# A change to a kernel

A Trainium2 kernel in raw Bass. Each change is traced through the code before it is run; then its result is given, and at the end why.

## The inputs

From the reference program:

~~~python
kernel_name = 'mk_dlrm_tower_d1_rec_r8_42eb0e'
~~~

The reference program's inputs, by name, type and shape:

~~~text
dense_ctx: float32 [512, 16]
ids: int32 [512, 39]
tbl_0: float32 [125000, 16]
tbl_1: float32 [12500, 16]
tbl_2: float32 [1250, 16]
tbl_3: float32 [1000, 16]
tbl_4: float32 [1250, 16]
tbl_5: float32 [1000, 16]
tbl_6: float32 [125000, 16]
tbl_7: float32 [1250, 16]
tbl_8: float32 [1250, 16]
tbl_9: float32 [125000, 16]
tbl_10: float32 [125000, 16]
tbl_11: float32 [12500, 16]
tbl_12: float32 [1250, 16]
tbl_13: float32 [125000, 16]
tbl_14: float32 [1000, 16]
tbl_15: float32 [125000, 16]
tbl_16: float32 [1250, 16]
tbl_17: float32 [1000, 16]
tbl_18: float32 [1250, 16]
tbl_19: float32 [1250, 16]
tbl_20: float32 [1000, 16]
tbl_21: float32 [1250, 16]
tbl_22: float32 [1000, 16]
tbl_23: float32 [125000, 16]
tbl_24: float32 [125000, 16]
tbl_25: float32 [1250, 16]
tbl_26: float32 [1250, 16]
tbl_27: float32 [125000, 16]
tbl_28: float32 [1000, 16]
tbl_29: float32 [125000, 16]
tbl_30: float32 [1250, 16]
tbl_31: float32 [1000, 16]
tbl_32: float32 [1250, 16]
tbl_33: float32 [1000, 16]
tbl_34: float32 [1250, 16]
tbl_35: float32 [125000, 16]
tbl_36: float32 [125000, 16]
tbl_37: float32 [1250, 16]
tbl_38: float32 [1250, 16]
W_top1: float32 [272, 512]
b_top1: float32 [512]
W_top2: float32 [512, 256]
b_top2: float32 [256]
W_top3: float32 [256, 1]
L0_rec_W0: float32 [1, 1521, 128]
L0_rec_W1: float32 [1, 4992, 128]
~~~

## The kernel

This version passes the check below. Parts that the changes do not touch are left out, as marked.

~~~python
from contextlib import ExitStack
import concourse.bass as bass
from concourse import mybir
F32 = mybir.dt.float32
BF16 = mybir.dt.bfloat16
F16 = mybir.dt.float16
F32R = mybir.dt.float32r
I32 = mybir.dt.int32
U8 = mybir.dt.uint8
ACT = mybir.ActivationFunctionType
ALU = mybir.AluOpType
B, M, D = 512, 39, 16
H = 128
CH = 128
NCH = B // CH
BB = 32
NB = CH // BB
GB = 8
NG = BB // GB
COLS = BB * D
P3 = 3 * M
PAIRS = M * (M + 1) // 2
NT = -(-PAIRS // 128)
FULL = NT - 1
LEFT = PAIRS - 128 * FULL
ROWS = [128] * FULL + [96]
DVE_ROUNDS = (1, 3, 5)
ACT_TO = [n - sum(m < n for m in DVE_ROUNDS) for n in range(NT + 1)]
DVE_TO = [n - ACT_TO[n] for n in range(NT + 1)]
LAG = 2
LAG1 = 4
G_AT = (3, 4, 6)
MO = M + 1
GC = MO * GB
SPREAD = 16 * GB
K = NCH * NB
TILES = NT * K
RING = 4
RING2 = 8
HOT = 5
DENSE, F1, F2 = 16, 512, 256
M1, M2 = F1 // 128, F2 // 128
SP = 125
VOCAB = [125000, 12500, 1250, 1000, 1250, 1000, 125000, 1250, 1250, 125000, 125000, 12500, 1250, 125000, 1000, 125000,
         1250, 1000, 1250, 1250, 1000, 1250, 1000, 125000, 125000, 1250, 1250, 125000, 1000, 125000, 1250, 1000, 1250,
         1000, 1250, 125000, 125000, 1250, 1250]
ORDER = [f for v in (1250, 1000) for f in range(M) if VOCAB[f] == v] + [f for f in range(M) if VOCAB[f] > 1250]
SETS = [(0, 8, 10), (8, 8, 10), (16, 9, 8)]
NS = 25
LOOKED = (3, 1, 1, 0)
def build_tower(nc, ids, tables, pair_w_a, pair_w_b, touches, select, w1, w_top1, w_dense, b_top1, w_top2, b_top2, w_top3,
                dense_t, ident_b, ident_f, small_ids, row_ids, small_tables, y):
    with ExitStack() as ctx:
        def sb(name, shape, dt=F32):
            return ctx.enter_context(nc.sbuf_tensor(name, shape, dt))
        def bank(name):
            return ctx.enter_context(nc.psum_tensor(name, [128, 512], F32))
        def sem(name):
            return ctx.enter_context(nc.semaphore(name))
# ... lines 60 to 79 left out
        emb = sb("emb", [128, NCH * M * D])
        rest = sb("rest", [128, M * D])
        parts = sb("parts", [128, D, 3, M], BF16)
        x3 = sb("x3", [P3, 2, NB * NG, D, GB], BF16)
        xs = sb("xs", [128, 2, 2, NG, MO], F32R)
        xblk = sb("xblk", [128, 2, 2, NG, GB, MO], F32R)
        with ExitStack() as early:
            def sb_early(name, shape, dt=F32):
                return early.enter_context(nc.sbuf_tensor(name, shape, dt))
# ... lines 89 to 103 left out
        prod_lo = sb("prod_lo", [128, RING2, COLS], F32R)
        g_sb = sb("g_sb", [128, 2, MO, CH])
        x1h = sb("x1h", [H, COLS])
        x1_hi = sb("x1_hi", [128, NG * H], F32R)
        x1_lo = sb("x1_lo", [128, NG * H], F32R)
        z2 = sb("z2", [128, CH])
        h1 = sb("h1", [128, M1, CH])
        h2 = sb("h2", [128, M2, CH])
# ... lines 112 to 116 left out
        x1_turn_bank = bank("x1_turn_bank")
        g_bank = [bank("g_bank0"), bank("g_bank1")]
        misc_bank = bank("misc_bank")
# ... lines 120 to 151 left out
        x3_a = sem("x3_a")
# ... lines 153 to 159 left out
        touched = sem("touched")
        pair_w_done = sem("pair_w_done")
        pair_w_split = sem("pair_w_split")
        xs_ones = sem("xs_ones")
        xt_done = sem("xt_done")
        xs_hi_done = sem("xs_hi_done")
        xs_lo_done = sem("xs_lo_done")
        xblk_zero = sem("xblk_zero")
        xblk_done = [sem("xblk_done0"), sem("xblk_done1")]
        l1_done = sem("l1_done")
        later_spread = sem("later_spread")
        later_ids_ok = sem("later_ids_ok")
        later_hot_done = sem("later_hot_done")
        later_row = sem("later_row")
        x1_kept = sem("x1_kept")
        x1_turned = sem("x1_turned")
        x1_rounded = sem("x1_rounded")
        x1_done = sem("x1_done")
        g_mm = sem("g_mm")
        g_act = sem("g_act")
        g_dve = sem("g_dve")
# ... lines 181 to 189 left out
        def wait(eng, s, value):
            if value > 0:
                eng.wait_ge(s, value)
        def upper(ap):
            return ap.bitcast(BF16).rearrange("p (n two) -> p n two", two=2)[:, :, 1]
        def by_d(ap):
            return ap.rearrange("p (i d) -> p d i", d=D)
        def low_bytes(ap):
            return ap.rearrange("p f r d -> p (f r d)").bitcast(U8).rearrange(
                "p (n d four) -> p n four d", d=D, four=4)[:, :, 0:2, :]
        def pieces(c):
            return c + 2
        def id_banks(n):
            return -(-(SETS[n][0] + SETS[n][1]) // 4)
        def first_gathered(c):
            return (0, 8, 16, NS)[LOOKED[c]]
        def lookups(c):
            return sum(LOOKED[:c + 1])
        def gathers(c):
            return 16 * (M - first_gathered(c))
        def block_rows(k):
            return x3[:, k // NB % 2, k % NB * NG:(k % NB + 1) * NG, :, :].rearrange("p g d b -> p (g d b)")
        def hi(n):
            return prod_hi[0:ROWS[n % NT], n % RING2, :]
        def lo(n):
            return prod_lo[:, n % RING2, :] if n % NT < FULL else prod_hi[32:64, n % RING2, :]
        def g_cols(k, g):
            b0 = (k % NB) * BB + g * GB
            return g_sb[:, k // NB % 2, :, b0:b0 + GB]
        block = ctx.enter_context(nc.Block())
        @block.sync
        def _(sp):
            def spread(k):
                sp.wait_ge(xs_lo_done, k + 1)
                wait(sp, g_mm, NG * (k - 1))
                for b in range(GB):
                    sp.dma_start(xblk[b::GB, k % 2, :, :, b, :].rearrange("p q g i -> p (q g) i").bitcast(F32),
                                 xs[b::GB, k % 2, :, :, :].rearrange("p q g i -> p (q g) i").bitcast(F32)
                                 ).then_inc(xblk_done[k % 2], 16)
            sp.dma_start(ids_sb[:, :], ids).then_inc(ids_in, 16)
            sp.dma_start(ids_i[:, :], small_ids).then_inc(ids_t_in, 16)
            sp.dma_start(eye_f[:, :], ident_f[0:NS, 0:NS]).then_inc(eye_in, 16)
            sp.dma_start(row_id[:, :, :], row_ids).then_inc(row_id_in, 16)
            for n, (f0, w, rows) in enumerate(SETS):
                by_p = small_tables[n].rearrange("f (p r) d -> p f (r d)", p=SP)
                for at in (slice(0, 112), slice(112, SP)):
                    sp.dma_start(tab[n][at, :, :, :], by_p[at]).then_inc(tab_in[n], 16)
            sp.dma_start(idb[:, :], ident_b).then_inc(small_in, 16)
            sp.wait_ge(onehot_done, 14)
            sp.dma_start(wa[:, :, :], pair_w_a).then_inc(pair_w_in, 16)
            sp.dma_start(wb[:, :, :], pair_w_b).then_inc(pair_w_in, 16)
            sp.dma_start(touch[:, :, :], touches).then_inc(pair_w_in, 16)
            sp.dma_start(sel[:, :, :], select).then_inc(small_in, 16)
            sp.wait_ge(gathered[0], gathers(0))
            sp.dma_start(idf[:, :], ident_f).then_inc(idf_in, 16)
            sp.wait_ge(xs_ones, 1)
            for k in range(K):
                if k < 2:
                    sp.wait_ge(xblk_zero, 2 + k)
                spread(k)
                if k == 0:
                    sp.wait_ge(touched, 1)
                    sp.wait_ge(looked_up, len(SETS))
                    sp.wait_ge(pair_w_sum, 1)
                    sp.dma_start(w1_sb[:, :, :], w1.rearrange("(i j) h -> j i h", i=M)).then_inc(w1_in, 16)
                if k == 1:
                    sp.dma_start(wt1[:, :, :], w_top1.rearrange("(k p) n -> p k n", p=128)).then_inc(mlp_in, 16)
                    sp.dma_start(wtd[:, :], w_dense).then_inc(mlp_in, 16)
                    sp.dma_start(bt1[:, :], b_top1).then_inc(mlp_in, 16)
                if k == 2:
                    sp.dma_start(wt2[:, :, :], w_top2.rearrange("(k p) n -> p k n", p=128)).then_inc(mlp_in, 16)
                    sp.dma_start(bt2[:, :], b_top2).then_inc(mlp_in, 16)
                    sp.dma_start(wt3[:, :], w_top3).then_inc(mlp_in, 16)
                    sp.dma_start(dense_sb[:, :], dense_t).then_inc(mlp_in, 16)
            sp.wait_ge(y_kept, NCH)
            sp.dma_start(y, y_sb[:, :]).then_inc(y_out, 16)
            sp.wait_ge(y_out, 16)
        @block.gpsimd
        def _(pool):
            pool.wait_ge(ids_in, 16)
            for c in range(NCH):
                for f in range(first_gathered(c), M):
                    at = (c * M + f) * D
                    pool.indirect_dma_start(
                        out=emb[:, at:at + D], out_offset=None, in_=tables[f],
                        in_offset=bass.IndirectOffsetOnAxis(ap=ids_sb[:, c * M + f:c * M + f + 1], axis=0),
                    ).then_inc(gathered[c], 16)
        @block.tensor
        def _(pe):
            def turn(c, half, to):
                pe.wait_ge(split_first_done, pieces(c))
                pe.wait_ge(split_mid, pieces(c))
                pe.wait_ge(split_done, pieces(c))
                out = to[0:P3, :].bitcast(BF16).rearrange("p (d b) -> p d b", b=CH)
                for d in range(D // 2):
                    mm = pe.transpose(out[:, d, :], parts[:, half * D // 2 + d, :, :].rearrange("b q i -> b (q i)"),
                                      idb[:, :])
                mm.then_inc(turned, 1)
            def select_pair(n):
                k, t = divmod(n, NT)
                if n % (NT * NB) == 0:
                    pe.wait_ge(x3_a, k // NB + 1)
                    pe.wait_ge(x3_b, k // NB + 1)
                wait(pe, sq_done, n - 1)
                pe.matmul(pair_bank[n % 2][0:ROWS[t], :], sel[:, t, 0:ROWS[t]], block_rows(k),
                          start=True, stop=True).then_inc(pair_sel, 1)
            def turn_x(k):
                wait(pe, xs_lo_done, k)
                pe.wait_ge(x3_b, k // NB + 1)
                for g in range(NG):
                    mm = pe.matmul(misc_bank[:, g * MO:g * MO + M], block_rows(k)[:, g * H:(g + 1) * H],
                                   sel[:, 0, 0:M], start=True, stop=True)
                mm.then_inc(xt_done, 1)
            def layer1(n):
                k, t = divmod(n, NT)
                pe.wait_ge(lo_done, n + 1)
                if t == 0:
                    wait(pe, x1_kept, k)
                p = slice(0, ROWS[t])
                mm = pe.matmul(x1_bank[:, :], pair_w_hi[p, t, :], hi(n), start=(t == 0), stop=(t == FULL))
                if t < FULL:
                    pe.matmul(x1_bank[:, :], pair_w_hi[p, t, :], lo(n), start=False, stop=False)
                    mm = pe.matmul(x1_bank[:, :], pair_w_lo[p, t, :], hi(n), start=False, stop=False)
                mm.then_inc(l1_done, 1)
            def turn_x1(k):
                pe.wait_ge(x1_kept, k + 1)
                wait(pe, x1_done, 2 * k)
                c, j = divmod(k, NB)
                if j == 0 and c + 1 < NCH and LOOKED[c + 1]:
                    pe.wait_ge(looked_ok, lookups(c + 1))
                for g in range(NG):
                    mm = pe.transpose(x1_turn_bank[:, g * H:(g + 1) * H], x1h[:, g * 128:(g + 1) * 128], idf[:, :])
                mm.then_inc(x1_turned, 1)
            def contract_d(k, g):
                if g == 0:
                    pe.wait_ge(x1_rounded, k + 1)
                    pe.wait_ge(xblk_done[k % 2], SPREAD * (k // 2 + 1))
                wait(pe, g_dve if g % 2 else g_act, 2 * k + g // 2)
                out = g_bank[g % 2][:, 0:GC]
                units = slice(g * H, (g + 1) * H)
                b_hi, b_lo = (xblk[:, k % 2, q, g, :, :].rearrange("p b i -> p (b i)") for q in range(2))
                pe.matmul(out, x1_hi[:, units], b_hi, start=True, stop=False)
                pe.matmul(out, x1_hi[:, units], b_lo, start=False, stop=False)
                if g % (NG // 2) == 0:
                    pe.wait_ge(x1_done, 2 * k + g // (NG // 2) + 1)
                pe.matmul(out, x1_lo[:, units], b_hi, start=False, stop=True).then_inc(g_mm, 1)
            def look_up_later(c, r0, r1):
                for r in range(r0, r1):
                    pe.wait_ge(later_hot_done, 10 * (c - 1) + r + 1)
                    for f in range(8):
                        mm = pe.matmul(x1_turn_bank[:, f * 3 * D:(f + 1) * 3 * D], later_hot[:, r % HOT, f, :],
                                       tab_parts0[:, f, r, :, :], start=(r == 0 and f == 0), stop=(r == 9 and f == 7))
                    mm.then_inc(later_row, 1)
            def layer2(c, i0, i1):
                if i0 == 0:
                    pe.wait_ge(g_act, 2 * NB * (c + 1))
                    pe.wait_ge(g_dve, 2 * NB * (c + 1))
                    wait(pe, y_kept, c)
                for i in range(i0, i1):
                    mm = pe.matmul(turn_bank[:, 0:CH], w1_sb[:, i, :], g_sb[:, c % 2, i, :], start=(i == 0), stop=(i == M - 1))
                if i1 == M:
                    mm.then_inc(z2_mm, 1)
            def columns(banks, m):
                return banks[m][:, m * CH:(m + 1) * CH]
            def h1_part(c, m, part, last=False):
                cols = slice(m * 128, (m + 1) * 128)
                w, rows = ((wtd[:, cols], dense_sb[:, c * CH:(c + 1) * CH]), (wt1[:, 0, cols], g_sb[:, c % 2, M, :]),
                           (wt1[:, 1, cols], z2[:, :]))[part]
                return pe.matmul(columns(h1_banks[last], m), w, rows, start=(part == 0), stop=(part == 2))
            def mlp1(c):
                pe.wait_ge(z2_done, c + 1)
                for m in range(M1):
                    for part in range(3):
                        mm = h1_part(c, m, part)
                    mm.then_inc(h1_mm, 1)
            def last_mlp1():
                for m in range(M1):
                    h1_part(NCH - 1, m, 1, True)
                pe.wait_ge(z2_done, NCH)
                for m in range(M1):
                    h1_part(NCH - 1, m, 2, True).then_inc(h1_mm, 1)
            def mlp2(c, last=False):
                if not last:
                    pe.wait_ge(h1_done, M1 * (c + 1))
                for m in range(M2):
                    for q in range(M1):
                        if last and m == 0:
                            pe.wait_ge(h1_done, M1 * c + q + 1)
                        mm = pe.matmul(columns(h2_banks[last], m), wt2[:, q, m * 128:(m + 1) * 128], h1[:, q, :],
                                       start=(q == 0), stop=(q == M1 - 1))
                    mm.then_inc(h2_mm, 1)
            def mlp3(c, last=False):
                if not last:
                    pe.wait_ge(h2_done, M2 * (c + 1))
                for q in range(M2):
                    if last:
                        pe.wait_ge(h2_done, M2 * c + q + 1)
                    mm = pe.matmul(y_bank[last][0:1, 0:CH], wt3[:, q:q + 1], h2[:, q, :], start=(q == 0),
                                   stop=(q == M2 - 1))
                mm.then_inc(y_mm, 1)
            def step(n):
                c, j, t = n // (NT * NB), n // NT % NB, n % NT
                m = n - LAG1
                k, u = divmod(m, NT)
                if n < TILES:
                    select_pair(n)
                if u == 0 and k >= 2:
                    contract_d(k - 2, 3)
                if m >= 0:
                    layer1(m)
                if t == 0 and n < TILES:
                    turn_x(n // NT)
                if u == 0 and k >= 1:
                    turn_x1(k - 1)
                if u in G_AT and k >= 1:
                    contract_d(k - 1, G_AT.index(u))
                if n >= TILES:
                    return
                if j == 1 and t < 3 and c + 1 < NCH and LOOKED[c + 1]:
                    if t == 0:
                        wait(pe, x1_done, 2 * NB * c)
                    look_up_later(c + 1, (0, 5, 7)[t], (5, 7, 10)[t])
                if j == 2 and c >= 1:
                    layer2(c - 1, 3 * t, 3 * t + 3)
                if j == 3 and c >= 1 and t < 6:
                    layer2(c - 1, 21 + 3 * t, 24 + 3 * t)
                if j == 3 and c + 1 < NCH and t == 2:
                    pe.wait_ge(xs_lo_done, n // NT + 1)
                    turn(c + 1, 0, misc_bank)
                if j == 3 and c + 1 < NCH and t == 4:
                    pe.wait_ge(x3_a, c + 2)
                    turn(c + 1, 1, misc_bank)
                if j == 0 and c >= 2 and t == 2:
                    mlp1(c - 2)
                if j == 0 and c >= 2 and t == 6:
                    mlp2(c - 2)
                if j == 1 and c >= 2 and t == 3:
                    mlp3(c - 2)
# ... lines 428 to 475 left out
            mlp1(NCH - 2)
            step(TILES + 2)
            step(TILES + 3)
            contract_d(K - 2, 3)
            mlp2(NCH - 2)
            turn_x1(K - 1)
            mlp3(NCH - 2)
            pe.wait_ge(xs_lo_done, K)
            for m in range(M1):
                h1_part(NCH - 1, m, 0, True)
            for g in range(NG):
                contract_d(K - 1, g)
            layer2(NCH - 1, 0, M)
            last_mlp1()
            mlp2(NCH - 1, True)
            mlp3(NCH - 1, True)
        @block.vector
        def _(dve):
            def split_rest(c, f0=0, f1=M):
                fields = slice(f0 * D, f1 * D)
                if LOOKED[c]:
                    dve.wait_ge(words_done, lookups(c) - (f1 < M))
                if f1 == M:
                    dve.wait_ge(gathered[c], gathers(c))
                wait(dve, split_mid, pieces(c - 1) if c else 0)
                x = emb[:, c * M * D + f0 * D:c * M * D + f1 * D]
                dve.tensor_tensor(rest[:, fields], x, upper(x), ALU.subtract).then_inc(split_left, 1)
            def split_lo(c, f0=0, f1=M):
                fields = slice(f0 * D, f1 * D)
                dve.wait_ge(split_left, pieces(c) - (f1 < M))
                wait(dve, turned, 2 * c)
                dve.tensor_tensor(parts[:, :, 2, f0:f1], by_d(rest[:, fields]), by_d(upper(rest[:, fields])),
                                  ALU.subtract).then_inc(split_done, 1)
            def one_hot(n):
                f0, w, rows = SETS[n]
                dve.wait_ge(small_ids_ok, n + 1)
                for r in range(rows):
                    dve.tensor_scalar(onehot[n][:, r, :, :].rearrange("p w b -> p (w b)"),
                                      small_ids_h[:, f0 * CH:(f0 + w) * CH], row_id[:, n, r:r + 1], None,
                                      ALU.is_equal).then_inc(onehot_done, 1)
            def words(n, c=0):
                f0, w, _ = SETS[n]
                done = lookups(c - 1) + n + 1 if c else n + 1
                dve.wait_ge(looked_ok, done)
                low, words_in = (later_low[:, :], later_looked) if c else (low_word[:, f0 * D:(f0 + w) * D],
                                                                           looked[:, f0:f0 + w, :, :])
                dve.scalar_tensor_tensor(low.rearrange("b (f d) -> b f d", d=D), words_in[:, :, 2, :], 256.0,
                                         words_in[:, :, 1, :], ALU.mult, ALU.add).then_inc(low_ok, 1)
                dve.wait_ge(low_ok, done)
                at = (c * M + f0) * D
                dve.tensor_tensor(emb[:, at:at + w * D].bitcast(I32).rearrange("b (f d) -> b f d", d=D),
                                  words_in[:, :, 0, :].bitcast(I32), low.rearrange("b (f d) -> b f d", d=D),
                                  ALU.bitwise_or).then_inc(words_done, 1)
            def keep_turned(c, to):
                dve.wait_ge(turned, 2 * c + 1)
                dve.tensor_copy(x3[:, c % 2, :, 0:D // 2, :].rearrange("p g d b -> p d g b"),
                                to[0:P3, :].bitcast(BF16).rearrange("p (d g b) -> p d g b", g=NB * NG, b=GB)).then_inc(x3_a, 1)
            def later_one_hot(c, r0, r1):
                wait(dve, later_ids_ok, 2 * c)
                for r in range(r0, r1):
                    wait(dve, later_row, 10 * (c - 1) + r + 1 - HOT)
                    dve.tensor_scalar(later_hot[:, r % HOT, :, :].rearrange("p w b -> p (w b)"),
                                      later_ids[:, c - 1, :, :].rearrange("p w b -> p (w b)"), row_id[:, 0, r:r + 1], None,
                                      ALU.is_equal).then_inc(later_hot_done, 1)
            def round_hi(n):
                k, t = divmod(n, NT)
                dve.wait_ge(sq_done, n + 1)
                wait(dve, l1_done, n + 1 - RING2)
                dve.tensor_copy(hi(n), prod[0:ROWS[t], n % RING, :]).then_inc(hi_dve, 1)
            def take_lo(n):
                k, t = divmod(n, NT)
                if t in DVE_ROUNDS:
                    dve.wait_ge(hi_dve, len(DVE_ROUNDS) * k + DVE_TO[t + 1])
                else:
                    dve.wait_ge(hi_act, (NT - len(DVE_ROUNDS)) * k + ACT_TO[t + 1])
                wait(dve, l1_done, n + 1 - RING2)
                rows = slice(0, 128) if t < FULL else slice(32, 64)
                dve.tensor_tensor(lo(n), prod[rows, n % RING, :], prod_hi[rows, n % RING2, :],
                                  ALU.subtract).then_inc(lo_done, 1)
            def tile(n):
                if n < TILES + 1 and (n - 1) % NT in DVE_ROUNDS:
                    round_hi(n - 1)
                if LAG <= n < TILES + LAG:
                    take_lo(n - LAG)
            def take_xs_lo(k):
                dve.wait_ge(xs_hi_done, k + 1)
                x_turned = misc_bank[:, 0:NG * MO].rearrange("p (g i) -> p g i", g=NG)[:, :, 0:M]
                dve.tensor_tensor(xs[:, k % 2, 1, :, 0:M], x_turned, xs[:, k % 2, 0, :, 0:M],
                                  ALU.subtract).then_inc(xs_lo_done, 1)
            def take_x1_lo(k):
                dve.wait_ge(x1_rounded, k + 1)
                for half in (slice(0, NG // 2 * H), slice(NG // 2 * H, NG * H)):
                    dve.tensor_tensor(x1_lo[:, half], x1_turn_bank[:, half], x1_hi[:, half],
                                      ALU.subtract).then_inc(x1_done, 1)
            def keep_g(k, g):
                dve.wait_ge(g_mm, NG * k + g + 1)
                dve.tensor_copy(g_cols(k, g), g_bank[g % 2][:, 0:GC].rearrange("p (b i) -> p i b", b=GB)).then_inc(g_dve, 1)
            def relu1(c, last=False):
                for m in range(M1):
                    dve.wait_ge(h1_mm, M1 * c + (m + 1 if last else M1))
                    dve.tensor_scalar(h1[:, m, :], h1_banks[last][m][:, m * CH:(m + 1) * CH], bt1[:, m:m + 1], 0.0,
                                      ALU.add, ALU.max).then_inc(h1_done, 1)
            def step(n):
                c, j, t = n // (NT * NB), n // NT % NB, n % NT
                k = n // NT
                splits = j == 3 and c + 1 < NCH
                looks = c + 1 < NCH and LOOKED[c + 1]
                if t == 1 and splits:
                    take_xs_lo(k)
                    split_lo(c + 1)
                tile(n)
                if t == 2 and not splits:
                    take_xs_lo(k)
                if t == 4 and splits:
                    keep_turned(c + 1, misc_bank)
                if t == 2 and k >= 2:
                    keep_g(k - 2, 1)
                if t == 5 and k >= 2:
                    keep_g(k - 2, 3)
                if t == 6 and k >= 1:
                    take_x1_lo(k - 1)
                if looks and j == 0 and t >= 2:
                    later_one_hot(c + 1, t - 2, t - 1)
                if looks and j == 1 and t < 3:
                    later_one_hot(c + 1, 5 + 2 * t, min(7 + 2 * t, 10))
                if looks and j == 1 and t == 6:
                    words(0, c + 1)
                if j == 0 and c >= 2 and t == 5:
                    relu1(c - 2)
                if j == 2 and t == 6 and c + 1 < NCH:
                    split_rest(c + 1)
            def zero_xblk(parity):
                dve.memset(xblk[:, parity, :, :, :, :].rearrange("p q g b i -> p (q g b i)").bitcast(F32),
                           0.0).then_inc(xblk_zero, 1)
            dve.memset(xs[:, :, :, :, :].rearrange("p a q g i -> p (a q g i)").bitcast(F32), 0.0).then_inc(xblk_zero, 1)
            zero_xblk(0)
            dve.wait_ge(xblk_zero, 1)
            dve.tensor_scalar(xs[:, :, 0, :, M], xs[:, :, 0, :, M].bitcast(F32), 1.0, None, ALU.add).then_inc(xs_ones, 1)
            dve.wait_ge(row_id_in, 16)
            for n in range(len(SETS)):
                one_hot(n)
            zero_xblk(1)
            words(0)
            words(1)
            split_rest(0, 0, SETS[2][0])
# ... lines 621 to 640 left out
                step(n)
            tile(TILES)
            tile(TILES + 1)
            keep_g(K - 2, 1)
            relu1(NCH - 2)
            keep_g(K - 2, 3)
            take_x1_lo(K - 1)
            keep_g(K - 1, 1)
            keep_g(K - 1, 3)
            relu1(NCH - 1, True)
        @block.scalar
        def _(act):
            def keep_turned(c):
                act.wait_ge(turned, 2 * c + 2)
                act.activation(x3[:, c % 2, :, D // 2:D, :].rearrange("p g d b -> p d g b"),
                               misc_bank[0:P3, :].bitcast(BF16).rearrange("p (d g b) -> p d g b", g=NB * NG, b=GB),
                               ACT.Copy).then_inc(x3_b, 1)
            def split_first(c, f0=0, f1=M):
                if LOOKED[c]:
                    act.wait_ge(words_done, lookups(c) - (f1 < M))
                if f1 == M:
                    act.wait_ge(gathered[c], gathers(c))
                wait(act, turned, 2 * c)
                act.activation(parts[:, :, 0, f0:f1],
                               by_d(upper(emb[:, c * M * D + f0 * D:c * M * D + f1 * D])), ACT.Copy).then_inc(split_first_done, 1)
            def split_second(c, f0=0, f1=M):
                act.wait_ge(split_left, pieces(c) - (f1 < M))
                wait(act, turned, 2 * c)
                act.activation(parts[:, :, 1, f0:f1],
                               by_d(upper(rest[:, f0 * D:f1 * D])), ACT.Copy).then_inc(split_mid, 1)
            def square(n):
                t = n % NT
                act.wait_ge(pair_sel, n + 1)
                wait(act, lo_done, n + 1 - RING)
                act.activation(prod[0:ROWS[t], n % RING, :], pair_bank[n % 2][0:ROWS[t], :], ACT.Square).then_inc(sq_done, 1)
            def round_hi(n):
                act.wait_ge(sq_done, n + 1)
                wait(act, l1_done, n + 1 - RING2)
                act.activation(hi(n), prod[0:ROWS[n % NT], n % RING, :], ACT.Copy).then_inc(hi_act, 1)
            def tile(n):
                if n < TILES:
                    square(n)
                if n >= 1 and (n - 1) % NT not in DVE_ROUNDS:
                    round_hi(n - 1)
            def keep_x1h(k):
                act.wait_ge(l1_done, NT * (k + 1))
                wait(act, x1_turned, k)
                act.activation(x1h[:, :], x1_bank[:, :], ACT.Copy).then_inc(x1_kept, 1)
            def keep_x1(k):
                act.wait_ge(x1_turned, k + 1)
                wait(act, g_mm, NG * k)
                wait(act, x1_done, 2 * k)
                act.activation(x1_hi[:, :], x1_turn_bank[:, :], ACT.Copy).then_inc(x1_rounded, 1)
            def round_xs(k):
                act.wait_ge(xt_done, k + 1)
                wait(act, xblk_done[k % 2], SPREAD * (k // 2))
                x_turned = misc_bank[:, 0:NG * MO].rearrange("p (g i) -> p g i", g=NG)[:, :, 0:M]
                act.activation(xs[:, k % 2, 0, :, 0:M], x_turned, ACT.Copy).then_inc(xs_hi_done, 1)
            def keep_g(k, g):
                act.wait_ge(g_mm, NG * k + g + 1)
                act.activation(g_cols(k, g), g_bank[g % 2][:, 0:GC].rearrange("p (b i) -> p i b", b=GB),
                               ACT.Copy).then_inc(g_act, 1)
            def keep_z2(c):
                act.wait_ge(z2_mm, c + 1)
                act.activation(z2[:, :], turn_bank[:, 0:CH], ACT.Copy).then_inc(z2_done, 1)
            def relu2(c, last=False):
                for m in range(M2):
                    act.wait_ge(h2_mm, M2 * c + (m + 1 if last else M2))
                    act.activation(h2[:, m, :], h2_banks[last][m][:, m * CH:(m + 1) * CH], ACT.Relu,
                                   bias=bt2[:, m:m + 1]).then_inc(h2_done, 1)
            def keep_y(c, last=False):
                act.wait_ge(y_mm, c + 1)
                act.activation(y_sb[:, c * CH:(c + 1) * CH], y_bank[last][0:1, 0:CH], ACT.Copy).then_inc(y_kept, 1)
            def step(n):
                c, j, t = n // (NT * NB), n // NT % NB, n % NT
                k = n // NT
                splits = j == 3 and c + 1 < NCH
                looks = c + 1 < NCH and LOOKED[c + 1]
                if t == 0 and j == 0 and c >= 2:
                    keep_z2(c - 2)
                tile(n)
                if t == 0:
                    round_xs(k)
                    if splits:
                        split_second(c + 1)
                if t == 3 and k >= 1:
                    keep_x1h(k - 1)
                if t == 1 and k >= 2:
                    keep_g(k - 2, 0)
                if t == 3 and looks and j == 1:
                    keep_looked_up(0, c + 1)
                if t == 4 and k >= 2:
                    keep_g(k - 2, 2)
                if t == 5 and k >= 1:
                    keep_x1(k - 1)
                if t == 5 and splits:
                    keep_turned(c + 1)
                if t == 1 and j == 1 and c >= 2:
                    relu2(c - 2)
                if t == 4 and j == 1 and c >= 2:
                    keep_y(c - 2)
                if j == 2 and t == 6 and c + 1 < NCH:
                    split_first(c + 1)
# ... lines 744 to 757 left out
            def keep_looked_up(n, c=0):
                f0, w, _ = SETS[n]
                if c:
                    act.wait_ge(later_row, 10 * c)
                else:
                    act.wait_ge(looked_up, n + 1)
                out = later_looked[:, :, :, :] if c else looked[:, f0:f0 + w, :, :]
                act.activation(out.rearrange("b f q d -> b (f q d)"),
                               (x1_turn_bank if c else look_bank[n])[:, 0:w * 3 * D], ACT.Copy).then_inc(looked_ok, 1)
            def keep_later_ids():
                for e in range(2 * (NCH - 2)):
                    act.wait_ge(later_spread, e + 1)
                    act.activation(later_ids[:, e // 2, e % 2 * 4:e % 2 * 4 + 4, :].rearrange("p w b -> p (w b)"),
                                   later_id_bank[e][0:SP, :], ACT.Copy).then_inc(later_ids_ok, 1)
# ... lines 772 to 798 left out
            keep_z2(NCH - 2)
            keep_g(K - 2, 0)
            keep_x1h(K - 1)
            keep_g(K - 2, 2)
            relu2(NCH - 2)
            keep_x1(K - 1)
            keep_y(NCH - 2)
            keep_g(K - 1, 0)
            keep_g(K - 1, 2)
            keep_z2(NCH - 1)
            relu2(NCH - 1, True)
            keep_y(NCH - 1, True)
def kernel(**inputs):
# ... lines 812 to 817 left out
    def give(name, a):
        arrays[name] = np.ascontiguousarray(a)
        args.append(nc.dram_tensor(name, arrays[name].shape, mybir.dt.from_np(arrays[name].dtype),
                                   kind="ExternalInput").ap())
        return args.pop()
# ... lines 823 to 826 left out
    small_tables = [give(f"small_{n}", np.stack([x[f"tbl_{f}"] for f in ORDER[f0:f0 + w]]))
                    for n, (f0, w, _) in enumerate(SETS)]
    small_ids = give("small_ids", by_field[:, :NS].T)
    row_ids = np.zeros((SP, len(SETS), 10), np.float32)
    for n, (_, _, rows) in enumerate(SETS):
        row_ids[:, n, :rows] = np.arange(SP * rows).reshape(SP, rows)
    row_ids = give("row_ids", row_ids)
    i, j = np.triu_indices(M, 1)
    i, j = np.concatenate([np.arange(M), i]), np.concatenate([np.arange(M), j])
    at = np.array(ORDER)
# ... lines 837 to 860 left out
    dense_t = give("dense_t", x["dense_ctx"].T)
    ident_f = give("ident_f", np.eye(128, dtype=np.float32))
    ident_b = give("ident_b", np.eye(128, dtype=ml_dtypes.bfloat16))
    y = nc.dram_tensor("y", (1, B), F32, kind="ExternalOutput").ap()
    build_tower(nc, ids, tables, pair_w_a, pair_w_b, touches, sel, w1, w_top1, w_dense, b_top1, w_top2, b_top2, w_top3,
                dense_t, ident_b, ident_f, small_ids, row_ids, small_tables, y)
    result = run_bass_kernel_spmd(nc, [arrays], core_ids=[0])
    return np.asarray(result.results[0]["y"]).reshape(B, 1)
~~~

## The check

Each version is built for the chip and then run in the instruction-level simulator with its race detector on. The run must end, and the outputs must be finite and agree with the reference within bounds. A version can fail by a data race, a semaphore race, a deadlock, NaN or inf, wrong values, a read of memory that it has not written, or a refusal by the build. The simulator fills memory that was never written with NaN and refuses most reads of bytes that still belong to an earlier tile.

## Change 1, to the kernel above

~~~diff
--- before.py
+++ after.py
@@ -29,10 +29,12 @@
 DVE_TO = [n - ACT_TO[n] for n in range(NT + 1)]
 LAG = 2
 LAG1 = 4
-G_AT = (3, 4, 6)
+G_AT = (3, 6)
 MO = M + 1
-GC = MO * GB
-SPREAD = 16 * GB
+QB = GB // 2
+QC = MO * QB
+HALF = D * QB
+XBUFS = 3
 K = NCH * NB
 TILES = NT * K
 RING = 4
@@ -49,7 +51,7 @@
 NS = 25
 LOOKED = (3, 1, 1, 0)
 def build_tower(nc, ids, tables, pair_w_a, pair_w_b, touches, select, w1, w_top1, w_dense, b_top1, w_top2, b_top2, w_top3,
-                dense_t, ident_b, ident_f, small_ids, row_ids, small_tables, y):
+                dense_t, ident_b, ident_f, own_row, small_ids, row_ids, small_tables, y):
     with ExitStack() as ctx:
         def sb(name, shape, dt=F32):
             return ctx.enter_context(nc.sbuf_tensor(name, shape, dt))
@@ -80,9 +82,9 @@
         emb = sb("emb", [128, NCH * M * D])
         rest = sb("rest", [128, M * D])
         parts = sb("parts", [128, D, 3, M], BF16)
-        x3 = sb("x3", [P3, 2, NB * NG, D, GB], BF16)
-        xs = sb("xs", [128, 2, 2, NG, MO], F32R)
-        xblk = sb("xblk", [128, 2, 2, NG, GB, MO], F32R)
+        x3 = sb("x3", [P3, 2, NB * NG * 2, D, QB], BF16)
+        own = sb("own", [128, QB])
+        xblk = sb("xblk", [128, XBUFS, NG, QB, MO])
         with ExitStack() as early:
             def sb_early(name, shape, dt=F32):
                 return early.enter_context(nc.sbuf_tensor(name, shape, dt))
@@ -104,8 +106,7 @@
         prod_lo = sb("prod_lo", [128, RING2, COLS], F32R)
         g_sb = sb("g_sb", [128, 2, MO, CH])
         x1h = sb("x1h", [H, COLS])
-        x1_hi = sb("x1_hi", [128, NG * H], F32R)
-        x1_lo = sb("x1_lo", [128, NG * H], F32R)
+        x1_t = sb("x1_t", [128, NG * H])
         z2 = sb("z2", [128, CH])
         h1 = sb("h1", [128, M1, CH])
         h2 = sb("h2", [128, M2, CH])
@@ -160,12 +161,10 @@
         touched = sem("touched")
         pair_w_done = sem("pair_w_done")
         pair_w_split = sem("pair_w_split")
-        xs_ones = sem("xs_ones")
+        own_in = sem("own_in")
         xt_done = sem("xt_done")
-        xs_hi_done = sem("xs_hi_done")
-        xs_lo_done = sem("xs_lo_done")
-        xblk_zero = sem("xblk_zero")
-        xblk_done = [sem("xblk_done0"), sem("xblk_done1")]
+        xblk_ones = sem("xblk_ones")
+        xblk_done = sem("xblk_done")
         l1_done = sem("l1_done")
         later_spread = sem("later_spread")
         later_ids_ok = sem("later_ids_ok")
@@ -173,7 +172,6 @@
         later_row = sem("later_row")
         x1_kept = sem("x1_kept")
         x1_turned = sem("x1_turned")
-        x1_rounded = sem("x1_rounded")
         x1_done = sem("x1_done")
         g_mm = sem("g_mm")
         g_act = sem("g_act")
@@ -208,28 +206,24 @@
         def gathers(c):
             return 16 * (M - first_gathered(c))
         def block_rows(k):
-            return x3[:, k // NB % 2, k % NB * NG:(k % NB + 1) * NG, :, :].rearrange("p g d b -> p (g d b)")
+            return x3[:, k // NB % 2, k % NB * NG * 2:(k % NB + 1) * NG * 2, :, :].rearrange("p g d b -> p (g d b)")
         def hi(n):
             return prod_hi[0:ROWS[n % NT], n % RING2, :]
         def lo(n):
             return prod_lo[:, n % RING2, :] if n % NT < FULL else prod_hi[32:64, n % RING2, :]
-        def g_cols(k, g):
-            b0 = (k % NB) * BB + g * GB
-            return g_sb[:, k // NB % 2, :, b0:b0 + GB]
+        def g_cols(k, pair, half):
+            b0 = (k % NB) * BB + pair * 2 * GB
+            return g_sb[:, k // NB % 2, :, b0:b0 + 2 * GB].rearrange("p i (g h b) -> p i g h b", g=2, b=QB)[:, :, :, half, :]
+        def g_bank_cols(half):
+            return g_bank[half][:, 0:2 * QC].rearrange("p (g b i) -> p i g b", g=2, b=QB)
         block = ctx.enter_context(nc.Block())
         @block.sync
         def _(sp):
-            def spread(k):
-                sp.wait_ge(xs_lo_done, k + 1)
-                wait(sp, g_mm, NG * (k - 1))
-                for b in range(GB):
-                    sp.dma_start(xblk[b::GB, k % 2, :, :, b, :].rearrange("p q g i -> p (q g) i").bitcast(F32),
-                                 xs[b::GB, k % 2, :, :, :].rearrange("p q g i -> p (q g) i").bitcast(F32)
-                                 ).then_inc(xblk_done[k % 2], 16)
             sp.dma_start(ids_sb[:, :], ids).then_inc(ids_in, 16)
             sp.dma_start(ids_i[:, :], small_ids).then_inc(ids_t_in, 16)
             sp.dma_start(eye_f[:, :], ident_f[0:NS, 0:NS]).then_inc(eye_in, 16)
             sp.dma_start(row_id[:, :, :], row_ids).then_inc(row_id_in, 16)
+            sp.dma_start(own[:, :], own_row).then_inc(own_in, 16)
             for n, (f0, w, rows) in enumerate(SETS):
                 by_p = small_tables[n].rearrange("f (p r) d -> p f (r d)", p=SP)
                 for at in (slice(0, 112), slice(112, SP)):
@@ -242,11 +236,8 @@
             sp.dma_start(sel[:, :, :], select).then_inc(small_in, 16)
             sp.wait_ge(gathered[0], gathers(0))
             sp.dma_start(idf[:, :], ident_f).then_inc(idf_in, 16)
-            sp.wait_ge(xs_ones, 1)
-            for k in range(K):
-                if k < 2:
-                    sp.wait_ge(xblk_zero, 2 + k)
-                spread(k)
+            for k in range(3):
+                sp.wait_ge(xblk_done, k + 1)
                 if k == 0:
                     sp.wait_ge(touched, 1)
                     sp.wait_ge(looked_up, len(SETS))
@@ -294,7 +285,7 @@
                 pe.matmul(pair_bank[n % 2][0:ROWS[t], :], sel[:, t, 0:ROWS[t]], block_rows(k),
                           start=True, stop=True).then_inc(pair_sel, 1)
             def turn_x(k):
-                wait(pe, xs_lo_done, k)
+                wait(pe, xblk_done, k)
                 pe.wait_ge(x3_b, k // NB + 1)
                 for g in range(NG):
                     mm = pe.matmul(misc_bank[:, g * MO:g * MO + M], block_rows(k)[:, g * H:(g + 1) * H],
@@ -313,26 +304,26 @@
                 mm.then_inc(l1_done, 1)
             def turn_x1(k):
                 pe.wait_ge(x1_kept, k + 1)
-                wait(pe, x1_done, 2 * k)
+                wait(pe, x1_done, k)
                 c, j = divmod(k, NB)
                 if j == 0 and c + 1 < NCH and LOOKED[c + 1]:
                     pe.wait_ge(looked_ok, lookups(c + 1))
                 for g in range(NG):
                     mm = pe.transpose(x1_turn_bank[:, g * H:(g + 1) * H], x1h[:, g * 128:(g + 1) * 128], idf[:, :])
                 mm.then_inc(x1_turned, 1)
-            def contract_d(k, g):
-                if g == 0:
-                    pe.wait_ge(x1_rounded, k + 1)
-                    pe.wait_ge(xblk_done[k % 2], SPREAD * (k // 2 + 1))
-                wait(pe, g_dve if g % 2 else g_act, 2 * k + g // 2)
-                out = g_bank[g % 2][:, 0:GC]
-                units = slice(g * H, (g + 1) * H)
-                b_hi, b_lo = (xblk[:, k % 2, q, g, :, :].rearrange("p b i -> p (b i)") for q in range(2))
-                pe.matmul(out, x1_hi[:, units], b_hi, start=True, stop=False)
-                pe.matmul(out, x1_hi[:, units], b_lo, start=False, stop=False)
-                if g % (NG // 2) == 0:
-                    pe.wait_ge(x1_done, 2 * k + g // (NG // 2) + 1)
-                pe.matmul(out, x1_lo[:, units], b_hi, start=False, stop=True).then_inc(g_mm, 1)
+            def contract_d(k, pair):
+                if pair == 0:
+                    pe.wait_ge(x1_done, k + 1)
+                    pe.wait_ge(xblk_done, k + 1)
+                wait(pe, g_act, 2 * k + pair)
+                wait(pe, g_dve, 2 * k + pair)
+                for at in range(2):
+                    g = 2 * pair + at
+                    for half in range(2):
+                        rows = slice(half * HALF, (half + 1) * HALF)
+                        mm = pe.matmul(g_bank[half][:, at * QC:(at + 1) * QC], x1_t[rows, g * H:(g + 1) * H],
+                                       xblk[rows, k % XBUFS, g, :, :].rearrange("p b i -> p (b i)"), start=True, stop=True)
+                mm.then_inc(g_mm, 1)
             def look_up_later(c, r0, r1):
                 for r in range(r0, r1):
                     pe.wait_ge(later_hot_done, 10 * (c - 1) + r + 1)
@@ -393,8 +384,6 @@
                 k, u = divmod(m, NT)
                 if n < TILES:
                     select_pair(n)
-                if u == 0 and k >= 2:
-                    contract_d(k - 2, 3)
                 if m >= 0:
                     layer1(m)
                 if t == 0 and n < TILES:
@@ -407,14 +396,14 @@
                     return
                 if j == 1 and t < 3 and c + 1 < NCH and LOOKED[c + 1]:
                     if t == 0:
-                        wait(pe, x1_done, 2 * NB * c)
+                        wait(pe, x1_done, NB * c)
                     look_up_later(c + 1, (0, 5, 7)[t], (5, 7, 10)[t])
                 if j == 2 and c >= 1:
                     layer2(c - 1, 3 * t, 3 * t + 3)
                 if j == 3 and c >= 1 and t < 6:
                     layer2(c - 1, 21 + 3 * t, 24 + 3 * t)
                 if j == 3 and c + 1 < NCH and t == 2:
-                    pe.wait_ge(xs_lo_done, n // NT + 1)
+                    pe.wait_ge(xblk_done, n // NT + 1)
                     turn(c + 1, 0, misc_bank)
                 if j == 3 and c + 1 < NCH and t == 4:
                     pe.wait_ge(x3_a, c + 2)
@@ -476,15 +465,14 @@
             mlp1(NCH - 2)
             step(TILES + 2)
             step(TILES + 3)
-            contract_d(K - 2, 3)
             mlp2(NCH - 2)
             turn_x1(K - 1)
             mlp3(NCH - 2)
-            pe.wait_ge(xs_lo_done, K)
+            pe.wait_ge(xblk_done, K)
             for m in range(M1):
                 h1_part(NCH - 1, m, 0, True)
-            for g in range(NG):
-                contract_d(K - 1, g)
+            for pair in range(2):
+                contract_d(K - 1, pair)
             layer2(NCH - 1, 0, M)
             last_mlp1()
             mlp2(NCH - 1, True)
@@ -529,7 +517,8 @@
             def keep_turned(c, to):
                 dve.wait_ge(turned, 2 * c + 1)
                 dve.tensor_copy(x3[:, c % 2, :, 0:D // 2, :].rearrange("p g d b -> p d g b"),
-                                to[0:P3, :].bitcast(BF16).rearrange("p (d g b) -> p d g b", g=NB * NG, b=GB)).then_inc(x3_a, 1)
+                                to[0:P3, :].bitcast(BF16).rearrange("p (d g b) -> p d g b", g=NB * NG * 2,
+                                                                    b=QB)).then_inc(x3_a, 1)
             def later_one_hot(c, r0, r1):
                 wait(dve, later_ids_ok, 2 * c)
                 for r in range(r0, r1):
@@ -557,19 +546,16 @@
                     round_hi(n - 1)
                 if LAG <= n < TILES + LAG:
                     take_lo(n - LAG)
-            def take_xs_lo(k):
-                dve.wait_ge(xs_hi_done, k + 1)
+            def spread_x(k):
+                dve.wait_ge(xt_done, k + 1)
+                wait(dve, g_mm, 2 * (k - XBUFS + 1))
                 x_turned = misc_bank[:, 0:NG * MO].rearrange("p (g i) -> p g i", g=NG)[:, :, 0:M]
-                dve.tensor_tensor(xs[:, k % 2, 1, :, 0:M], x_turned, xs[:, k % 2, 0, :, 0:M],
-                                  ALU.subtract).then_inc(xs_lo_done, 1)
-            def take_x1_lo(k):
-                dve.wait_ge(x1_rounded, k + 1)
-                for half in (slice(0, NG // 2 * H), slice(NG // 2 * H, NG * H)):
-                    dve.tensor_tensor(x1_lo[:, half], x1_turn_bank[:, half], x1_hi[:, half],
-                                      ALU.subtract).then_inc(x1_done, 1)
-            def keep_g(k, g):
-                dve.wait_ge(g_mm, NG * k + g + 1)
-                dve.tensor_copy(g_cols(k, g), g_bank[g % 2][:, 0:GC].rearrange("p (b i) -> p i b", b=GB)).then_inc(g_dve, 1)
+                dve.tensor_tensor(xblk[:, k % XBUFS, :, :, 0:M], x_turned.unsqueeze(2).to_broadcast([128, NG, QB, M]),
+                                  own[:, :].unsqueeze(1).unsqueeze(3).to_broadcast([128, NG, QB, M]),
+                                  ALU.mult).then_inc(xblk_done, 1)
+            def keep_g(k, pair):
+                dve.wait_ge(g_mm, 2 * k + pair + 1)
+                dve.tensor_copy(g_cols(k, pair, 1), g_bank_cols(1)).then_inc(g_dve, 1)
             def relu1(c, last=False):
                 for m in range(M1):
                     dve.wait_ge(h1_mm, M1 * c + (m + 1 if last else M1))
@@ -581,19 +567,17 @@
                 splits = j == 3 and c + 1 < NCH
                 looks = c + 1 < NCH and LOOKED[c + 1]
                 if t == 1 and splits:
-                    take_xs_lo(k)
+                    spread_x(k)
                     split_lo(c + 1)
                 tile(n)
                 if t == 2 and not splits:
-                    take_xs_lo(k)
+                    spread_x(k)
                 if t == 4 and splits:
                     keep_turned(c + 1, misc_bank)
-                if t == 2 and k >= 2:
+                if t == 1 and k >= 2:
+                    keep_g(k - 2, 0)
+                if t == 4 and k >= 2:
                     keep_g(k - 2, 1)
-                if t == 5 and k >= 2:
-                    keep_g(k - 2, 3)
-                if t == 6 and k >= 1:
-                    take_x1_lo(k - 1)
                 if looks and j == 0 and t >= 2:
                     later_one_hot(c + 1, t - 2, t - 1)
                 if looks and j == 1 and t < 3:
@@ -604,17 +588,12 @@
                     relu1(c - 2)
                 if j == 2 and t == 6 and c + 1 < NCH:
                     split_rest(c + 1)
-            def zero_xblk(parity):
-                dve.memset(xblk[:, parity, :, :, :, :].rearrange("p q g b i -> p (q g b i)").bitcast(F32),
-                           0.0).then_inc(xblk_zero, 1)
-            dve.memset(xs[:, :, :, :, :].rearrange("p a q g i -> p (a q g i)").bitcast(F32), 0.0).then_inc(xblk_zero, 1)
-            zero_xblk(0)
-            dve.wait_ge(xblk_zero, 1)
-            dve.tensor_scalar(xs[:, :, 0, :, M], xs[:, :, 0, :, M].bitcast(F32), 1.0, None, ALU.add).then_inc(xs_ones, 1)
+            dve.wait_ge(own_in, 16)
+            dve.tensor_copy(xblk[:, :, :, :, M].rearrange("p a g b -> p (a g) b"),
+                            own[:, :].unsqueeze(1).to_broadcast([128, XBUFS * NG, QB])).then_inc(xblk_ones, 1)
             dve.wait_ge(row_id_in, 16)
             for n in range(len(SETS)):
                 one_hot(n)
-            zero_xblk(1)
             words(0)
             words(1)
             split_rest(0, 0, SETS[2][0])
@@ -641,19 +620,18 @@
                 step(n)
             tile(TILES)
             tile(TILES + 1)
+            keep_g(K - 2, 0)
+            relu1(NCH - 2)
             keep_g(K - 2, 1)
-            relu1(NCH - 2)
-            keep_g(K - 2, 3)
-            take_x1_lo(K - 1)
+            keep_g(K - 1, 0)
             keep_g(K - 1, 1)
-            keep_g(K - 1, 3)
             relu1(NCH - 1, True)
         @block.scalar
         def _(act):
             def keep_turned(c):
                 act.wait_ge(turned, 2 * c + 2)
                 act.activation(x3[:, c % 2, :, D // 2:D, :].rearrange("p g d b -> p d g b"),
-                               misc_bank[0:P3, :].bitcast(BF16).rearrange("p (d g b) -> p d g b", g=NB * NG, b=GB),
+                               misc_bank[0:P3, :].bitcast(BF16).rearrange("p (d g b) -> p d g b", g=NB * NG * 2, b=QB),
                                ACT.Copy).then_inc(x3_b, 1)
             def split_first(c, f0=0, f1=M):
                 if LOOKED[c]:
@@ -688,18 +666,11 @@
                 act.activation(x1h[:, :], x1_bank[:, :], ACT.Copy).then_inc(x1_kept, 1)
             def keep_x1(k):
                 act.wait_ge(x1_turned, k + 1)
-                wait(act, g_mm, NG * k)
-                wait(act, x1_done, 2 * k)
-                act.activation(x1_hi[:, :], x1_turn_bank[:, :], ACT.Copy).then_inc(x1_rounded, 1)
-            def round_xs(k):
-                act.wait_ge(xt_done, k + 1)
-                wait(act, xblk_done[k % 2], SPREAD * (k // 2))
-                x_turned = misc_bank[:, 0:NG * MO].rearrange("p (g i) -> p g i", g=NG)[:, :, 0:M]
-                act.activation(xs[:, k % 2, 0, :, 0:M], x_turned, ACT.Copy).then_inc(xs_hi_done, 1)
-            def keep_g(k, g):
-                act.wait_ge(g_mm, NG * k + g + 1)
-                act.activation(g_cols(k, g), g_bank[g % 2][:, 0:GC].rearrange("p (b i) -> p i b", b=GB),
-                               ACT.Copy).then_inc(g_act, 1)
+                wait(act, g_mm, 2 * k)
+                act.activation(x1_t[:, :], x1_turn_bank[:, :], ACT.Copy).then_inc(x1_done, 1)
+            def keep_g(k, pair):
+                act.wait_ge(g_mm, 2 * k + pair + 1)
+                act.activation(g_cols(k, pair, 0), g_bank_cols(0), ACT.Copy).then_inc(g_act, 1)
             def keep_z2(c):
                 act.wait_ge(z2_mm, c + 1)
                 act.activation(z2[:, :], turn_bank[:, 0:CH], ACT.Copy).then_inc(z2_done, 1)
@@ -719,10 +690,8 @@
                 if t == 0 and j == 0 and c >= 2:
                     keep_z2(c - 2)
                 tile(n)
-                if t == 0:
-                    round_xs(k)
-                    if splits:
-                        split_second(c + 1)
+                if t == 0 and splits:
+                    split_second(c + 1)
                 if t == 3 and k >= 1:
                     keep_x1h(k - 1)
                 if t == 1 and k >= 2:
@@ -730,7 +699,7 @@
                 if t == 3 and looks and j == 1:
                     keep_looked_up(0, c + 1)
                 if t == 4 and k >= 2:
-                    keep_g(k - 2, 2)
+                    keep_g(k - 2, 1)
                 if t == 5 and k >= 1:
                     keep_x1(k - 1)
                 if t == 5 and splits:
@@ -799,12 +768,12 @@
             keep_z2(NCH - 2)
             keep_g(K - 2, 0)
             keep_x1h(K - 1)
-            keep_g(K - 2, 2)
+            keep_g(K - 2, 1)
             relu2(NCH - 2)
             keep_x1(K - 1)
             keep_y(NCH - 2)
             keep_g(K - 1, 0)
-            keep_g(K - 1, 2)
+            keep_g(K - 1, 1)
             keep_z2(NCH - 1)
             relu2(NCH - 1, True)
             keep_y(NCH - 1, True)
@@ -861,8 +830,9 @@
     dense_t = give("dense_t", x["dense_ctx"].T)
     ident_f = give("ident_f", np.eye(128, dtype=np.float32))
     ident_b = give("ident_b", np.eye(128, dtype=ml_dtypes.bfloat16))
+    own_row = give("own_row", np.tile(np.eye(QB, dtype=np.float32), (128 // QB, 1)))
     y = nc.dram_tensor("y", (1, B), F32, kind="ExternalOutput").ap()
     build_tower(nc, ids, tables, pair_w_a, pair_w_b, touches, sel, w1, w_top1, w_dense, b_top1, w_top2, b_top2, w_top3,
-                dense_t, ident_b, ident_f, small_ids, row_ids, small_tables, y)
+                dense_t, ident_b, ident_f, own_row, small_ids, row_ids, small_tables, y)
     result = run_bass_kernel_spmd(nc, [arrays], core_ids=[0])
     return np.asarray(result.results[0]["y"]).reshape(B, 1)
~~~

### Trace

1. The diff in order.
 - Constants: `G_AT=(3, 6)`, `QB`=4, `QC`=160, `HALF`=64, `XBUFS`=3; `GC` and `SPREAD` go.
 - Buffers: `x3` becomes [117,2,32,16,4]. `own` [128,4] is new. `xblk` becomes [128,3,4,4,40] F32. `xs` goes, and `x1_hi`/`x1_lo` become `x1_t`.
 - Semaphores: `own_in`, `xblk_ones` and one `xblk_done` come in; `xs_*`, `xblk_zero` and `x1_rounded` go.
 - Helpers `block_rows`, `g_cols` and `g_bank_cols` change.
 - SP: the `own` load is added, the spread DMAs go, and the weight loads wait on `xblk_done`.
 - PE: waits of `turn_x` and `turn_x1`, `contract_d` by pair, the lookup wait, the `turn` wait, the tail.
 - DVE: `spread_x`, `keep_g`, the ones copy, the tail. ACT: `keep_x1`, `keep_g`, no `round_xs`, the tail.
 - Host: `own_row`.

2. Layout. `block_rows(k)` takes 8 groups of 16*4 columns, 512 in all. Slice g of 128 columns puts half*64 + d*4 + b on the partitions of `misc_bank`. `x1h` has the same column order, so `x1_t` has the same partition order. `own_row` is eye(4) tiled 32 times, so own[p,b'] is 1 where p%4 == b'. Hence `xblk` is x times a delta, and a contraction over 64 rows gives four batch items by 40 columns. Column M holds `own`, which gives the sum over d. `g_cols` addresses b0 + g*8 + half*4 + b, matching group g = 2*pair + at. The values agree.

3. Operands. In `spread_x`, out, in0 and in1 each have free dims [4,4,39], three of them. in0 is the only PSUM input, and the step-0 broadcasts are inputs only. In the ones copy, "(a g)" merges steps 640 and 160 with g=4: 4*160=640, so it merges. Both `keep_g` sides are [40,2,4]; 2*4*40=320 columns fit in 512. `contract_d` uses F32 for both operands, at base rows 0 or 64, and the output is 160 columns in one bank. All legal.

4. Do the two row tiles break a PSUM rule? The Trainium skill's PSUM page warns that different row tiles must not write one bank together. Rows 0-63 write only `g_bank[0]` and rows 64-127 only `g_bank[1]`. The second `at` uses start=True in the same bank, which clears bits but keeps the data of the finished first group; nothing accumulates onto that group later. Only the last matmul increments `g_mm`, and the TensorE page says matmuls complete in program order, concurrent tiles included.

5. Who orders the ones column? `.then_inc(xblk_ones, 1)` has no waiter in any printed line, and the left-out unchanged lines cannot name a new semaphore. PE reads column M after `pe.wait_ge(xblk_done, k + 1)`. The copy is an early DVE instruction, and `spread_x(0)` comes much later on the same DVE. The PSUM page calls that queue strict FIFO, the VectorE page says the next op does not start until the pipe empties, and engine-attached increments fire on completion. The same page warns that this drain does not make a same-engine read-after-write safe. Here, though, the reader is PE, and between the two DVE also waits on its own later increments: `dve.wait_ge(low_ok, done)` and, in `take_lo(1)` onward, `hi_dve`. By the increment of `xblk_done`, the copy has long completed. A detector that ignores engine order for completed writes would be the only objection; this is a residual risk.

6. Ring of `xblk`. k=0,1,2: the wait value is at most 0 and the buffers are fresh. k=3: g_mm >= 2, so both pairs of k=0 are done and buffer 0 is free. k=15: g_mm >= 26, the end of k=12. Correct by `wait(dve, g_mm, 2 * (k - XBUFS + 1))`.

7. `misc_bank`: in `step` only `spread_x` reads it now, besides the turned copies. `turn_x(k)` waits `xblk_done` >= k, and `turn` half 0 waits k+1. Half 1 waits `x3_a`, the next `turn_x` waits `x3_b`. No reader is left open.

8. `g_bank`: `contract_d(k,pair)` waits `g_act` and `g_dve` >= 2k+pair, covering both evacuations of the pair before. `layer2` needs 8(c+1), and two increments per k over four k give 8. Reuse of `g_sb[c%2]` starts at PE step 28c+14, after `mlp1(c-2)` at 28c+2, so `g_mm` carries that order.

9. `x1_t` and `x1_turn_bank`: `keep_x1(k)` waits `g_mm` >= 2k, so contraction k-1 has finished reading. `turn_x1(k)` waits `x1_done` >= k, and ACT is now the only reader. The lookup waits `x1_done` >= 4c: all earlier blocks.

10. Deadlock in the steady state. PE runs `contract_d(k-2,0)` at step 7k and pair 1 at 7k+3. DVE and ACT evacuate at 7k+1 and 7k+4. `x1_done` for k-2 comes from ACT step 7(k-1)+5, after `turn_x1` at 7(k-1)+4. `spread_x(k)` at 7k+1 or 7k+2 needs contraction k-3, whose pair 1 was at 7k-4. No cycle.

11. The tail. Step TILES+3 runs `contract_d(14,1)`, needing 29 on both counters. ACT gives it with `keep_g(K-2,0)` after `keep_z2`, and DVE with its first tail `keep_g`. `turn_x1(15)` needs `x1_kept` 16, after l1_done 112. `contract_d(15,0)` needs 30 and 30, `contract_d(15,1)` 31 and 31, `layer2` 32 and 32. Each has its increment earlier in that engine's order, and `relu1(NCH-2)` sits after `mlp1`, which PE runs before step TILES+2.

12. Does removing `round_xs` loosen the weight DMAs on SP? The old chain implied ACT had finished step 0. The new `spread_x(0)` follows `tile(2)`, whose `take_lo(0)` waits `hi_act` >= 1 from ACT step 1. It also needs `xt_done`, hence `x3_b`. Also `touched`, `looked_up` and `pair_w_sum` remain. The DMA is ordered at least as strongly.

13. Memory: all changed buffers shrink, so space is fine. `z2`, `h1` and `h2` move down 2 KiB over the early region. Their first writes come at c >= 2, long after the early buffers. The full layout is in left-out lines; nothing printed shows a clash.

14. First reads: `own` is guarded by `dve.wait_ge(own_in, 16)`, and columns 0:M of `xblk` by `xblk_done`. All 128 rows of `x_turned` are written by `turn_x`.

15. Weighing: no fault followed to failure. The riskiest access is PE's read of `xblk[..., M]`, closed by in-order DVE completion ahead of `xblk_done`. The forecast is a pass.

Verdict before the run: it passes the check (chance of passing: 83 in 100).

### Result

The version passed the check. It also gave the right result on a Trainium2 chip.

## Why change 1 passed

A near version deadlocked:

~~~text
DeadlockException: Deadlock detected!
simulate(): machine quiescent with 6 timeline(s) still parked — deadlock:
  Core 0: DVE waits for PE, PE waits for DVE.
  Core 0: DVE is stuck at I-2582 (TensorTensor, kernel.py:552): g_mm (Sem154) is 3 and must be >= 4. PE I-1085 (Matmult, kernel.py:323) would add 1, but comes 16 instructions after I-1066, where PE is stuck; 28 more instructions would add to it.
  Core 0: PE is stuck at I-1066 (EventSemaphore, just before kernel.py:275): xblk_done (Sem145) is 3 and must be >= 4. DVE I-2582 (TensorTensor, kernel.py:552) would add 1, but DVE is stuck at it; 12 more instructions would add to it.
[cut]
~~~

From that version to this one:

~~~diff
--- before.py
+++ after.py
@@ -35,4 +35,5 @@
 QC = MO * QB
 HALF = D * QB
+XBUFS = 3
 K = NCH * NB
 TILES = NT * K
@@ -84,5 +85,5 @@
         x3 = sb("x3", [P3, 2, NB * NG * 2, D, QB], BF16)
         own = sb("own", [128, QB])
-        xblk = sb("xblk", [128, 2, NG, QB, MO])
+        xblk = sb("xblk", [128, XBUFS, NG, QB, MO])
         with ExitStack() as early:
             def sb_early(name, shape, dt=F32):
@@ -322,5 +323,5 @@
                         rows = slice(half * HALF, (half + 1) * HALF)
                         mm = pe.matmul(g_bank[half][:, at * QC:(at + 1) * QC], x1_t[rows, g * H:(g + 1) * H],
-                                       xblk[rows, k % 2, g, :, :].rearrange("p b i -> p (b i)"), start=True, stop=True)
+                                       xblk[rows, k % XBUFS, g, :, :].rearrange("p b i -> p (b i)"), start=True, stop=True)
                 mm.then_inc(g_mm, 1)
             def look_up_later(c, r0, r1):
@@ -548,7 +549,7 @@
             def spread_x(k):
                 dve.wait_ge(xt_done, k + 1)
-                wait(dve, g_mm, 2 * (k - 1))
+                wait(dve, g_mm, 2 * (k - XBUFS + 1))
                 x_turned = misc_bank[:, 0:NG * MO].rearrange("p (g i) -> p g i", g=NG)[:, :, 0:M]
-                dve.tensor_tensor(xblk[:, k % 2, :, :, 0:M], x_turned.unsqueeze(2).to_broadcast([128, NG, QB, M]),
+                dve.tensor_tensor(xblk[:, k % XBUFS, :, :, 0:M], x_turned.unsqueeze(2).to_broadcast([128, NG, QB, M]),
                                   own[:, :].unsqueeze(1).unsqueeze(3).to_broadcast([128, NG, QB, M]),
                                   ALU.mult).then_inc(xblk_done, 1)
@@ -590,5 +591,5 @@
             dve.wait_ge(own_in, 16)
             dve.tensor_copy(xblk[:, :, :, :, M].rearrange("p a g b -> p (a g) b"),
-                            own[:, :].unsqueeze(1).to_broadcast([128, 2 * NG, QB])).then_inc(xblk_ones, 1)
+                            own[:, :].unsqueeze(1).to_broadcast([128, XBUFS * NG, QB])).then_inc(xblk_ones, 1)
             dve.wait_ge(row_id_in, 16)
             for n in range(len(SETS)):
~~~

The tightest place is the wait in `spread_x`, in the last block of a chunk. At k=3, `splits` is true, so DVE runs `spread_x(3)` at step 22, before `tile`. PE reaches `pe.wait_ge(xblk_done, n // NT + 1)` at step 23, needing 4. It issues `contract_d(1, 1)` only at step 24 (m=20, k=2, u=6).

The near version waited for `2 * (k - 1)`, which is 4, on a two-buffer ring. `contract_d(0, 0)`, `contract_d(0, 1)` and `contract_d(1, 0)` give 3. The fourth increment sits behind PE's own wait. The message shows this pair: DVE at I-2582 has `g_mm` at 3 and needs 4; PE at I-1066 has `xblk_done` at 3 and needs 4.

With `XBUFS = 3`, `wait(dve, g_mm, 2 * (k - XBUFS + 1))` asks for 2 at k=3, met by block 0, whose second pair runs at step 17. That is also exactly the reuse bound: block 3 takes slot 0, last read by block 0. `contract_d` reads `k % XBUFS`, and the ones copy fills `XBUFS * NG` groups, so the third slot also has column M. The deciding rule comes from the code: a wait must be met by increments that precede the other engine's dependent wait. The message confirms it.

The trace in hindsight. The forecast was right. Steps 6 and 10 decided it: `spread_x(k)` needs block k-3, whose second pair runs at step 7k-4; step 7 named the `turn` wait for k+1 that closes the near version's cycle.

Step 5 is false in "`take_lo(1)` onward, `hi_dve`" as a wait before the first `spread_x`: `take_lo(1)` runs at step 3 and `spread_x(0)` at step 2, where `take_lo(0)` waits on `hi_act`. The `low_ok` wait does stand before it.

Step 12's "The DMA is ordered at least as strongly" holds for the load of `w1_sb`, but not for the loads at k=2. There the old `spread(2)` also waited for `g_mm` >= 4, the whole of block 0. Now SP waits only for `xblk_done` >= 3, and `spread_x(2)` asks nothing of `g_mm`, while `contract_d(0, 1)` runs at PE step 17, after DVE's `spread_x(2)` at step 16 in the schedule. The pass shows that this looser order did no harm.

Step 13 is false in "all changed buffers shrink": `x3` stays at 8192 bytes per partition and `own` adds 16.

Steps 5, 12 and 13 leaned on left-out lines. The pass settles the doubts about the unwaited `xblk_ones` and the layout for the checker.

To carry over. When a DMA-filled double buffer becomes one written in order by a compute engine, compare the step that frees each slot with the other engine's next wait on that writer, especially in blocks where the write comes early. If the freeing step lies behind that wait, the ring is too short.
